# A change to a kernel

A Trainium2 kernel in raw Bass. Each change is traced through the code before it is run; then its result is given, and at the end why.

## The inputs

From the reference program:

~~~python
kernel_name = 'mk_gnn_ffn_d1_gnn_r8_d09e81'
~~~

The reference program's inputs, by name, type and shape:

~~~text
x: float32 [384, 1024]
src: int32 [6144]
dst: int32 [6144]
edge_type_5: int32 [6144]
L0_gnn_edge_type_weights: float32 [4]
L0_gnn_wq: float32 [1024, 1024]
L0_gnn_bq: float32 [1024]
L0_gnn_wk: float32 [1024, 1024]
L0_gnn_bk: float32 [1024]
L0_gnn_wv: float32 [1024, 1024]
L0_gnn_bv: float32 [1024]
L0_gnn_wiq: float32 [1024, 1024]
L0_gnn_biq: float32 [1024]
L0_gnn_wik: float32 [1024, 1024]
L0_gnn_bik: float32 [1024]
L0_gnn_wiv: float32 [1024, 1024]
L0_gnn_biv: float32 [1024]
L0_gnn_wo: float32 [1024, 1024]
L0_gnn_bo: float32 [1024]
L0_ffn_ln_g: float32 [1024]
L0_ffn_ln_b: float32 [1024]
L0_ffn_router_w: float32 [1024, 8]
L0_ffn_eg: float32 [8, 1024]
L0_ffn_eb: float32 [8, 1024]
L0_ffn_W1: float32 [8, 1024, 512]
L0_ffn_b1: float32 [8, 512]
L0_ffn_W2: float32 [8, 1024, 512]
L0_ffn_b2: float32 [8, 512]
L0_ffn_Wo: float32 [8, 512, 1024]
L0_ffn_bo: float32 [8, 1024]
~~~

## The kernel

This version passes the check below. Parts that the changes do not touch are left out, as marked.

~~~python
from contextlib import ExitStack, contextmanager
import numpy as np
import concourse.bass as bass
from concourse import mybir
from concourse.alu_op_type import AluOpType as ALU
F32 = mybir.dt.float32
F32R = mybir.dt.float32r
F16 = mybir.dt.float16
I32 = mybir.dt.int32
U32 = mybir.dt.uint32
ACT = mybir.ActivationFunctionType
AX = mybir.AxisListType.X
P = 128
N = 384
NT = N // P
D = 1024
KT = D // P
HEADS = 16
HD = D // HEADS
EDGES = 6144
EG = EDGES // P
NE = 8
# ... lines 23 to 28 left out
CW = 512
CE = CK * CW
GNN_CHUNKS = 7 * 4
EXP_CHUNKS = 6
CAP = P
# ... lines 34 to 36 left out
def expert_order():
    order = []
    for e in range(NE + 1):
        if e < NE:
            order += [(e, 0), (e, 1), (e, 2), (e, 3)]
        if e > 0:
# ... lines 43 to 49 stand in the diff
LNB_FREE = OUT_LAST + 8
XF_FREE = LNB_FREE + 1
UP_LAST = CHUNKS - 5
SLOT = [c % 3 for c in range(OUT_LAST)] + [4] + [(3, 0, 1, 2, 4)[j % 5] for j in range(len(EXPERT_ORDER))]
# ... lines 54 to 62 stand in the diff
    return max((p for p in range(c) if RAW[p] == RAW[c]), default=None)
def raw_loads(c):
    return sum(1 for p in range(c + 1) if RAW[p] == RAW[c])
def gnn_ffn(nc, x, src, dst, ety, srcb, dstb, ew, wg, bcols, bo, lng, lnb, lnbc_in, rw, egc, ebc, wf, b1, b2, be, out):
    ctx = ExitStack()
    with ctx:
        def sem(name):
            return ctx.enter_context(nc.semaphore(name))
        def psum(name, shape, dt=F32):
            return ctx.enter_context(nc.psum_tensor(name, shape, dt))
        def sb(stack, name, shape, dt):
            return stack.enter_context(nc.sbuf_tensor(name, shape, dt))
        raw = sb(ctx, "raw", [P, 3, CE], F32)
        hi = [sb(ctx, f"hi{s}", [P, CE], F32R) for s in range(3)]
        lo = [sb(ctx, f"lo{s}", [P, CE], F32R) for s in range(3)]
# ... lines 78 to 80 left out
        gnn = ExitStack()
        with gnn:
# ... lines 83 to 86 left out
            v_hi = sb(gnn, "v_hi", [P, NT, D], F32R)
            v_lo = sb(gnn, "v_lo", [P, NT, D], F32R)
            mask8 = sb(gnn, "mask8", [P, NT, N], F32)
            with ExitStack() as early:
                xin = sb(early, "xin", [P, NT, D], F32)
                src_i = sb(early, "src_i", [P, 2, PIECE * P], I32)
                dst_i = sb(early, "dst_i", [P, 2, PIECE * P], I32)
                keyb = sb(early, "keyb", [P, PIECE * P], F32)
                eqt = sb(early, "eqt", [P, 2, WIN * P], F32)
# ... lines 96 to 108 left out
        with ExitStack() as ffn:
            xres = sb(ffn, "xres", [P, NT, D], F32)
            raw5 = sb(ffn, "raw5", [P, CE], F32)
            lngb, lnbb = raw5[:, 0:D], raw5[:, D:2 * D]
            x2sg = sb(ffn, "x2sg", [P, 2 * CW], F32)
            x2c, sg, bob = x2sg[:, 0:CW], x2sg[:, CW:2 * CW], x2sg[:, 0:D]
            with ExitStack() as last:
                yg = sb(last, "yg", [P, 2 * NT, D], F32)
            xg = sb(ffn, "xg", [P, 2, D], F32)
            xg_hi = sb(ffn, "xg_hi", [P, 2, KT, P], F32R)
            xg_lo = sb(ffn, "xg_lo", [P, 2, KT, P], F32R)
            hi.append(sb(ffn, "hi3", [P, CE], F32R))
            lo.append(sb(ffn, "lo3", [P, CE], F32R))
# ... lines 122 to 131 stand in the diff
            xf, u = xfb[:, 0:NT, :], xfb[:, NT, :]
            brow = sb(ffn, "brow", [48, 2 * D], F32R)
            with ExitStack() as router:
                xft = sb(router, "xft", [P, KT, P], F32)
            raws += [raw5[:, :], xfb[:, NT - 1:NT + 1, :].rearrange("p a d -> p (a d)")]
            hh = sb(ffn, "hh", [P, CW], F32)
            with ExitStack() as router2:
# ... lines 139 to 141 left out
            rws = sb(ffn, "rws", [P, KT, NE], F32)
# ... lines 143 to 146 left out
            r3 = sb(ffn, "r3", [P, 10, NT], F32)
# ... lines 148 to 153 left out
            most = sb(ffn, "most", [P, 1], I32)
            over_cols = sb(ffn, "over_cols", [P, 2, KT], F32)
            lnbc, bw = over_cols[:, 0, :], over_cols[:, 1, :]
            rows_u = sb(ffn, "rows_u", [P, 2, NT], U32)
# ... lines 158 to 160 left out
        zbuf = nc.dram_tensor("z_rows", (N, D), F32, kind="Internal").ap()
        ybuf = nc.dram_tensor("y_rows", (LAST[0] * CAP, D), F32, kind="Internal").ap()
        mbuf = nc.dram_tensor("mask_rows", (N * N + WIN * P, 1), F32, kind="Internal").ap()
        mask_rows = mbuf[0:N * N, :].rearrange("(t p j) o -> p t (j o)", t=NT, p=P)
        ps = psum("ps", [P, 8, CW])
# ... lines 166 to 172 stand in the diff
        stats_ready, rstd_ready, pool_chain = sem("stats_ready"), sem("rstd_ready"), sem("pool_chain")
        normed, x_turned, x_hi, x_lo = sem("normed"), sem("x_turned"), sem("x_hi"), sem("x_lo")
        dve_chain, act_chain = sem("dve_chain"), sem("act_chain")
        bank_hi, group_evacuated = sem("bank_hi"), sem("group_evacuated")
        types_ready, base_filled, base_ready, base_stored = sem("types_ready"), sem("base_filled"), sem("base_ready"), sem("base_stored")
        places_ready, scattered, mask_in = sem("places_ready"), sem("scattered"), sem("mask_in")
        score_ready, score_max, exp_done, normalised = (
            sem("score_ready"), sem("score_max"), sem("exp_done"), sem("normalised"))
        first_inverse, first_normalised = sem("first_inverse"), sem("first_normalised")
        p_turned, at_hi_done, at_lo_done = sem("p_turned"), sem("at_hi_done"), sem("at_lo_done")
        o_ready, o_hi_done, o_lo_done = sem("o_ready"), sem("o_hi_done"), sem("o_lo_done")
        proj_ready, resid_in = sem("proj_ready"), sem("resid_in")
        stored = sem("stored")
        ffn_in, rows_in, ffn_consts, rows_ready = sem("ffn_in"), sem("rows_in"), sem("ffn_consts"), sem("rows_ready")
        resid_ready, var_ready, fr_ready, z_ready = sem("resid_ready"), sem("var_ready"), sem("fr_ready"), sem("z_ready")
        xf_turned, xft_ready, logits_ready, z_stored = sem("xf_turned"), sem("xft_ready"), sem("logits_ready"), sem("z_stored")
        gap_ready, gates_ready, sel_ready, pos_ready = sem("gap_ready"), sem("gates_ready"), sem("sel_ready"), sem("pos_ready")
        slot_oh_ready, tok_summed, tok_ready, rows_u_ready = sem("slot_oh_ready"), sem("tok_summed"), sem("tok_ready"), sem("rows_u_ready")
# ... lines 191 to 198 stand in the diff
        slot_gates, y_half, y_hi_done, y_lo_done = sem("slot_gates"), sem("y_half"), sem("y_hi_done"), sem("y_lo_done")
        rows_scaled, tile_added, last_summed, out_ready = sem("rows_scaled"), sem("tile_added"), sem("last_summed"), sem("out_ready")
# ... lines 201 to 207 stand in the diff
        def f0(e):
            return GNN_CHUNKS + 6 * e - 2
        def up_chunks(e):
            return f0(e) + (2 if e == 0 else 0)
# ... lines 212 to 223 left out
        last_rows = raws[RAW[UP_LAST]][:, 0:2 * NT * P].rearrange("p (e t s) -> p e t s", e=2, t=NT)
        last_slots = hi[SLOT[UP_LAST]][:, D:D + 2 * NT * P].rearrange("p (e t s) -> p e t s", e=2, t=NT)
        y_hi = [hi[SLOT[c]][:, 0:D] for c in (UP_LAST, UP_LAST + 1)]
        y_lo = [lo[SLOT[c]][:, 0:D] for c in (UP_LAST, UP_LAST + 1)]
        slot_gate = r3[:, 7, 0:2]
        lg, eq, ranked, oh1, gates, oh2, pos, tmp, posm, over_gate = (r8[:, j, :, :] for j in range(10))
# ... lines 230 to 235 left out
        def x_bank(t, half):
            return B[4 * half + t]
# ... lines 238 to 244 stand in the diff
            tokens = engine.value_load(most[0:1, 0:1])
            with engine.If(tokens > CAP):
                with engine.Fori(0, NE) as e:
                    yield e
                if at_end is not None:
                    engine.wait_ge(*at_end)
        block = ctx.enter_context(nc.Block())
        @block.sync
        def _(sp):
            xv = x.rearrange("(t p) d -> p t d", p=P)
            for t in range(NT):
                sp.dma_start(xin[:, t, :], xv[:, t, :]).then_inc(x_in[t], 16)
            def load(c):
                if raw_before(c) is not None:
                    wait_lo(sp, raw_before(c))
                srcw = wg[c] if c < GNN_CHUNKS else wf[EXPERT_ORDER[c - GNN_CHUNKS][0], EXPERT_ORDER[c - GNN_CHUNKS][1]]
                sp.dma_start(raws[RAW[c]], srcw).then_inc(raw_ready[RAW[c]], 16)
            for c in range(GNN_CHUNKS + 2):
                load(c)
                if c == 3:
                    sp.wait_ge(base_ready, 1)
                    sp.dma_start(mask_rows, mask8[:, :, :]).then_inc(base_stored, 16)
            sp.wait_ge(score_ready, NT * HEADS)
            for t in range(NT):
                sp.dma_start(xres[:, t, :], xv[:, t, :]).then_inc(resid_in, 16)
            for a, b in ((bob, bo), (lngb, lng), (lnbb, lnb)):
                sp.dma_start(a, b.partition_broadcast(P)).then_inc(resid_in, 16)
            for a, b in ((rws[:, :, :], rw), (lnbc, lnbc_in), (egb[:, 0, :, :], egc), (egb[:, 1, :, :], ebc)):
                sp.dma_start(a, b).then_inc(ffn_in, 16)
            sp.wait_ge(rows_in, 1)
# ... lines 275 to 286 stand in the diff
            stores = 0
            for c in range(LNB_FREE, CHUNKS):
                if stores < LAST[0] and c == min(f0(stores + 2) + 8, CHUNKS - 1):
                    y_store(stores, stores % 2)
                    stores += 1
                if c == XF_FREE:
                    sp.wait_ge(sel_set, 1)
                load(c)
            with crowded(sp, at_end=(over_added, NE * (NT - 1))) as e:
                sp.wait_ge(over_expert, e + 1)
                sp.wait_ge(over_sel, e + 1)
                for j in range(EXP_CHUNKS):
                    if j >= 3:
                        sp.wait_ge(over_w_lo, e * EXP_CHUNKS + (j - 2))
                    sp.dma_start(raws[j % 3], wf[bass.ds(e, 1), j].rearrange("o p c -> (o p) c")).then_inc(over_raw[j % 3], 16)
                for j, a in enumerate((egc, ebc)):
                    sp.dma_start(over_cols[:, j, :], a[:, bass.ds(e, 1), :].rearrange("p o k -> p (o k)")).then_inc(over_cols_in, 16)
                for t in range(1, NT):
                    if t > 1:
                        sp.wait_ge(over_turned, e * (NT - 1) + (t - 1))
                    sp.dma_start(xg[:, 1, :], zbuf[t * P:(t + 1) * P, :]).then_inc(over_z_in, 16)
            for n in range(2 * NT):
                rows, cut = slice(n % NT * P, (n % NT + 1) * P), slice(n // NT * CW, (n // NT + 1) * CW)
                sp.wait_ge(out_ready, n + 1)
                sp.dma_start(out[rows, cut], xres[:, n % NT, cut]).then_inc(stored, 16)
            sp.wait_ge(stored, 16 * 2 * NT)
        @block.gpsimd
        def _(pool):
            chain = [0]
            def link(ins):
                chain[0] += 1
                ins.then_inc(pool_chain, 1)
                pool.wait_ge(pool_chain, chain[0])
# ... lines 320 to 359 left out
            pool.iota(r8[:, 11, :, :], pattern=[[0, NT], [CAP, NE]], base=0, channel_multiplier=0,
                      allow_small_or_imprecise_dtypes=True).then_inc(ffn_consts, 1)
            for h in range(HEADS):
                pool.wait_ge(first_inverse, h + 1)
                pool.tensor_scalar(pr[:, h % 2, 0, :], pr[:, h % 2, 0, :], rinv[:, h % 2, 0:1], None,
                                   ALU.mult).then_inc(first_normalised, 1)
            def add_bias(t):
                pool.tensor_tensor(xres[:, t, :], xres[:, t, :], bob, ALU.add).then_inc(resid_ready, 1)
# ... lines 368 to 370 left out
            pool.memset(brow_f[:, :], 0.0).then_inc(rows_in, 1)
            for t in range(1, NT):
                add_bias(t)
            for t in range(NT):
                pool.wait_ge(var_ready, 2 * t + 1)
                pool.tensor_tensor(fr[:, t, 4:5], fr[:, t, 0:1], halfneg, ALU.pow).then_inc(fr_ready, 1)
# ... lines 377 to 385 stand in the diff
                                        in_offset=bass.IndirectOffsetOnAxis(ap=rows_u[:, j, t:t + 1], axis=0)).then_inc(y_rows_in[j][t], 16)
            def gather_tokens(e, par):
                pool.indirect_dma_start(out=xg[:, par, :], out_offset=None, in_=zbuf[:, :],
                                        in_offset=bass.IndirectOffsetOnAxis(ap=slot_tok[:, e:e + 1], axis=0)).then_inc(gathered[par], 16)
# ... lines 390 to 400 left out
            for e in range(NE):
# ... lines 402 to 404 left out
                if e == NE - 1:
                    pool.wait_ge(rows_u_ready, 1)
                    pool.wait_ge(y_stored[0], 16 * 3)
# ... lines 408 to 416 stand in the diff
                        gather_rows(n)
                    for n in (4, 5):
                        t, j = GATHERS[n]
                        pool.wait_ge(rows_scaled, n - 3)
                        ins = pool.tensor_tensor(xres[:, t, :], xres[:, t, :], yg[:, YG_SLOT[n], :], ALU.add)
# ... lines 422 to 424 left out
                if 1 <= e < NE - 2:
                    pool.wait_ge(chunk_used, f0(e) + 5)
                    select(e + 2, (e + 2) % 3)
        @block.scalar
        def _(act):
            for j, a in enumerate((src, dst, ety)):
# ... lines 431 to 438 left out
            def split_hi(c):
                act.wait_ge(raw_ready[RAW[c]], 16 * raw_loads(c))
                if before(c):
                    act.wait_ge(chunk_used, before(c))
                act.activation(hi[SLOT[c]][:, :], raws[RAW[c]], ACT.Copy).then_inc(hi_done, 1)
            chain = [0]
            def link(ins):
                chain[0] += 1
                ins.then_inc(act_chain, 1)
                act.wait_ge(act_chain, chain[0])
# ... lines 449 to 484 left out
            for h in range(HEADS + 2):
                if h >= 2:
                    o, rows = h - 2, slice(HD * (h % 2), HD * (h % 2) + HD)
# ... lines 488 to 499 left out
            split_hi(GNN_CHUNKS)
# ... lines 501 to 511 left out
            act.activation(r3[:, 8, :], r3[:, 7, :], ACT.Sigmoid)
            act.activation(r3[:, 9, :], r3[:, 7, :], ACT.Sigmoid, scale=-1.0).then_inc(gates_ready, 1)
            def scale_tokens(e, par):
                for a in range(2):
                    if e == 0 and a == 1:
                        act.wait_ge(dve_scaled, 1)
                        act.sem_inc(xg_scaled, 1)
                        act.activation(xg_hi[:, par, 4:8, :].rearrange("p k n -> p (k n)"), xg[:, par, CW:D], ACT.Copy).then_inc(xg_hi_done, 1)
# ... lines 520 to 522 left out
                        ins = act.activation(xg[:, par, k * P:(k + 1) * P], B[5 + a][:, (k % 4) * P:(k % 4 + 1) * P],
                                             ACT.Identity, scale=egb[:, 0, e, k:k + 1], bias=egb[:, 1, e, k:k + 1])
                    ins.then_inc(xg_scaled, 1)
# ... lines 526 to 534 stand in the diff
            scale_tokens(0, 0)
            for e in range(NE):
                nxt = [k if FIRST <= k < CHUNKS else None for k in range(f0(e) + 3, f0(e) + 9)]
                if e:
                    turned_hi(e - 1, (e - 1) % 2)
# ... lines 540 to 546 stand in the diff
                    if k:
                        split_hi(k)
            turned_hi(NE - 1, (NE - 1) % 2)
# ... lines 550 to 556 left out
            act.wait_ge(most_ready, 1)
            for n in (4, 5):
                t, j = GATHERS[n]
                act.wait_ge(y_rows_in[j][t], 16)
                act.activation(yg[:, YG_SLOT[n], :], yg[:, YG_SLOT[n], :], ACT.Copy, scale=r3[:, 8 + j, t:t + 1]).then_inc(rows_scaled, 1)
# ... lines 562 to 566 left out
            with crowded(act) as e:
                act.wait_ge(over_expert, e + 1)
                for j in range(EXP_CHUNKS):
                    act.wait_ge(over_raw[j % 3], e * 32 + 16 * (j // 3 + 1))
                    act.activation(hi[j][:, :], raws[j % 3], ACT.Copy).then_inc(over_w_hi, 1)
                act.wait_ge(over_cols_in, e * 32 + 32)
                for t in range(1, NT):
                    step = e * (NT - 1) + t
                    act.wait_ge(over_turned, step)
                    for k in range(KT):
                        ins = act.activation(xg[:, 0, k * P:(k + 1) * P], B[5 + k // 4][:, (k % 4) * P:(k % 4 + 1) * P],
                                             ACT.Identity, scale=over_cols[:, 0, k:k + 1], bias=over_cols[:, 1, k:k + 1])
                    ins.then_inc(over_scaled, 1)
# ... lines 580 to 586 stand in the diff
        def _(dve):
            chain = [0]
            def link(ins):
                chain[0] += 1
                ins.then_inc(dve_chain, 1)
                dve.wait_ge(dve_chain, chain[0])
            def split_lo(c):
                dve.wait_ge(hi_done, c + 1)
                dve.tensor_tensor(lo[SLOT[c]][:, :], raws[RAW[c]], f32(hi[SLOT[c]][:, :]), ALU.subtract).then_inc(lo_done, 1)
# ... lines 596 to 600 left out
            def x_norm(t):
                dve.wait_ge(rstd_ready, t + 1)
                dve.tensor_scalar(xin[:, t, :], xin[:, t, :], mv[:, t, 0:1], rs[:, 3 + t:4 + t], ALU.subtract, ALU.mult).then_inc(normed, 1)
            def x_rest(n):
                half, t = X_HALVES[n]
                dve.wait_ge(x_hi, n + 1)
                cut = (slice(None), slice(CK * half, CK * (half + 1)), slice(t * P, (t + 1) * P))
                dve.tensor_tensor(xt_lo[cut], x_bank(t, half).rearrange("p (k n) -> p k n", k=CK),
                                  f32(xt_hi[cut]), ALU.subtract).then_inc(x_lo, 1)
# ... lines 610 to 615 left out
            split_lo(0)
            for n in range(2 * NT):
                x_rest(n)
            split_lo(1)
            def evac(i):
                m, h = HALVES[i]
                group = i
                n0 = sum(NT if NAMES[HALVES[j][0]] == "v2" else 4 for j in range(i))
                if NAMES[m] == "v2":
                    for t in range(NT):
                        dve.wait_ge(bank_hi, n0 + t + 1)
                        cut = (slice(None), t, slice(h * CW, (h + 1) * CW))
                        ins = dve.tensor_tensor(v_lo[cut], banks(group)[t][:, :], f32(v_hi[cut]), ALU.subtract)
# ... lines 629 to 661 left out
            def duplicates(q):
# ... lines 663 to 677 left out
                dve.tensor_tensor(bits[:, 1, part], colf[:, 2, part], colf[:, 3, part], ALU.add).then_inc(places_ready, 1)
# ... lines 679 to 687 left out
            def maxima(h):
                if h >= 2:
                    dve.wait_ge(p_turned, NT * (h - 1))
                for i in range(NT):
                    dve.wait_ge(score_ready, NT * h + i + 1)
                    dve.tensor_tensor_reduce(out=pr[:, h % 2, i, :], in0=B[i][:, 0:N], in1=mask8[:, i, :],
                                             scale=-SCALE8, scalar=BIG, op0=ALU.add, op1=ALU.min,
                                             accum_out=negmax[:, h % 2, i:i + 1]).then_inc(score_max, 1)
            def normalise(h):
                dve.wait_ge(exp_done, NT * (h + 1))
                link(dve.reciprocal(rinv[:, h % 2, 1:NT], rsum[:, h % 2, 1:NT]))
                for i in range(1, NT):
                    dve.tensor_scalar(pr[:, h % 2, i, :], pr[:, h % 2, i, :], rinv[:, h % 2, i:i + 1], None,
                                      ALU.mult).then_inc(normalised, 1)
# ... lines 702 to 707 left out
            for h in range(HEADS + 2):
                if h + 1 < HEADS:
                    maxima(h + 1)
                if h >= 2:
                    o, rows = h - 2, slice(HD * (h % 2), HD * (h % 2) + HD)
                    dve.wait_ge(o_hi_done, o + 1)
                    dve.scalar_tensor_tensor(out=t_lo[rows, o // 2, :], in0=B[6 + h % 2][rows, 0:N],
                                             scalar=gbias[rows, 1, o // 2:o // 2 + 1], in1=f32(t_hi[rows, o // 2, :]),
                                             op0=ALU.add, op1=ALU.subtract).then_inc(o_lo_done, 1)
                if h == 3:
                    split_lo(OUT_LAST - 1)
                if h < HEADS:
                    for j in range(NT):
# ... lines 721 to 723 left out
                        dve.tensor_tensor(at_lo[:, h % 2, j, :], B[3 + j][:, 0:N], f32(at_hi[:, h % 2, j, :]),
                                          ALU.subtract).then_inc(at_lo_done, 1)
                if h + 1 < HEADS:
# ... lines 727 to 736 stand in the diff
                link(ins)
                link(dve.bn_aggr(to, stat.rearrange("p a b -> p (a b)")))
            def centre(t, h):
                cut = slice(h * CW, (h + 1) * CW)
                dve.scalar_tensor_tensor(out=u[:, cut], in0=xres[:, t, cut], scalar=fmv[:, t, 0:1], in1=lngb[:, cut],
                                         op0=ALU.subtract, op1=ALU.mult).then_inc(u_ready, 1)
            def scale_logits(t):
                link(dve.scalar_tensor_tensor(out=lg[:, t, :], in0=LOGITS[t], scalar=fr[:, t, 4:5], in1=bw,
                                              op0=ALU.mult, op1=ALU.add))
            for t in range(NT):
                dve.wait_ge(resid_ready, t + 1)
                for h in range(2):
                    cut = slice(h * CW, (h + 1) * CW)
                    dve.wait_ge(proj_ready, 2 * t + h + 1)
                    link(dve.tensor_tensor(xres[:, t, cut], xres[:, t, cut], B[2 * t + h], ALU.add))
# ... lines 752 to 755 left out
                    dve.wait_ge(xf_turned, 2 * t)
                centre(t, 0)
# ... lines 758 to 763 stand in the diff
                                              op0=ALU.mult, op1=ALU.add))
# ... lines 765 to 776 stand in the diff
                return v.unsqueeze(2).to_broadcast([P, NT, NE])
            def largest(values, top, onehot):
                link(dve.tensor_reduce(top, values, AX, ALU.max))
                link(dve.tensor_tensor(eq, values, wide(top), ALU.is_equal))
                link(dve.tensor_tensor(ranked, eq, order, ALU.mult))
                link(dve.tensor_reduce(mx, ranked, AX, ALU.max))
                link(dve.tensor_tensor(onehot, ranked, wide(mx), ALU.is_equal))
            dve.wait_ge(ffn_consts, 6)
            dve.wait_ge(logits_ready, NT)
            scale_logits(NT - 1)
            largest(lg, m1, oh1)
            link(dve.scalar_tensor_tensor(out=gates, in0=oh1, scalar=NEG, in1=lg, op0=ALU.mult, op1=ALU.add))
            largest(gates, m2, oh2)
            dve.tensor_tensor(sel16[:, :, :], oh1, oh2, ALU.add).then_inc(sel_ready, 1)
            dve.tensor_tensor(r3[:, 7, :], m1, m2, ALU.subtract).then_inc(gap_ready, 1)
            dve.wait_ge(sel_ready, 1)
            link(dve.tensor_scalar(tmp, sel16[:, :, :], -1024.0, 1024.0, ALU.mult, ALU.add))
            dve.wait_ge(pos_ready, 1)
            link(dve.tensor_copy(pos, B[3][:, 0:NT * NE].rearrange("p (t e) -> p t e", t=NT)))
            link(dve.tensor_tensor(posm, pos, tmp, ALU.add))
            for e in range(NE):
                for t in range(NT):
                    ins = dve.tensor_scalar(slot_oh[:, e, t, :], slots16[:, :], posm[:, t, e:e + 1], None, ALU.is_equal)
                ins.then_inc(slot_oh_ready, 1)
# ... lines 801 to 828 stand in the diff
                    dve.wait_ge(xg_hi_done, 2 * e + a + 1)
                    dve.tensor_tensor(xg_lo[:, par, half, :].rearrange("p k n -> p (k n)"), xg[:, par, a * CW:(a + 1) * CW],
                                      f32(xg_hi[:, par, half, :]).rearrange("p k n -> p (k n)"), ALU.subtract).then_inc(xg_lo_done, 1)
            def hidden_lo(e, par):
                dve.wait_ge(ht_hi_done, e + 1)
                dve.tensor_tensor(ht_lo[:, par, :, :].rearrange("p k n -> p (k n)"), B[2],
                                  f32(ht_hi[:, par, :, :]).rearrange("p k n -> p (k n)"), ALU.subtract).then_inc(ht_lo_done, 1)
            def store_y(e, par):
                dve.wait_ge(chunk_used, f0(e + 1) + 6 if e < NE - 1 else CHUNKS)
# ... lines 838 to 842 left out
            for k in range(4, 8):
                ins = dve.tensor_scalar(xg[:, 0, k * P:(k + 1) * P], B[6][:, (k % 4) * P:(k % 4 + 1) * P],
                                        egb[:, 0, 0, k:k + 1], egb[:, 1, 0, k:k + 1], ALU.mult, ALU.add)
            ins.then_inc(dve_scaled, 1)
            tokens_lo(0, 0)
# ... lines 848 to 854 stand in the diff
                    store_y(e - 2, e % 2)
                if nxt[0]:
                    split_lo(nxt[0])
                if e == NE - 1:
                    wait_lo(dve, UP_LAST)
                    for j in range(2):
                        for t in range(NT):
                            ins = dve.tensor_scalar(last_rows[:, j, t, :], slots16[:, :], posm[:, t, LAST[j]:LAST[j] + 1], None, ALU.is_equal)
                    ins.then_inc(last_oh, 1)
                if nxt[1]:
                    split_lo(nxt[1])
                dve.wait_ge(chunk_used, up_chunks(e) + 2)
                if e:
                    dve.wait_ge(h_ready, e)
# ... lines 869 to 886 stand in the diff
                link(dve.scalar_tensor_tensor(out=xres[:, t, :], in0=yg[:, YG_SLOT[n], :], scalar=r3[:, 8 + j, t:t + 1],
                                              in1=xres[:, t, :], op0=ALU.mult, op1=ALU.add))
            def y_rest(e, cut):
                dve.scalar_tensor_tensor(out=y_lo[e][:, cut], in0=y[:, e, cut], scalar=slot_gate[:, e:e + 1], in1=f32(y_hi[e][:, cut]),
                                         op0=ALU.mult, op1=ALU.subtract).then_inc(y_lo_done, 1)
# ... lines 892 to 898 left out
            y_rest(0, slice(0, D))
            add_rows(3)
            dve.wait_ge(chunk_used, CHUNKS)
            halves = [slice(0, CW), slice(CW, D)]
# ... lines 903 to 907 left out
            for half in range(2):
                for t in range(NT):
# ... lines 910 to 912 left out
                    dve.tensor_tensor(xres[:, t, halves[half]], xres[:, t, halves[half]], B[SUM_BANKS[t][half]],
                                      ALU.add).then_inc(out_ready, 1)
            dve.wait_ge(out_ready, 2 * NT)
            with crowded(dve) as e:
                dve.tensor_copy(fr[:, :, 7:8], over_gate[:, :, bass.ds(e, 1)])
                dve.tensor_copy(selx[:, 0, :], sels[:, bass.ds(e, 1)].to_broadcast([48, P])).then_inc(over_sel, 1)
                dve.wait_ge(over_sel, e + 1)
                for j in range(EXP_CHUNKS):
                    dve.wait_ge(over_w_hi, e * EXP_CHUNKS + (j + 1))
                    dve.tensor_tensor(lo[j][:, :], raws[j % 3], f32(hi[j][:, :]), ALU.subtract).then_inc(over_w_lo, 1)
                for t in range(1, NT):
                    step = e * (NT - 1) + t
                    dve.wait_ge(over_hi, step)
                    dve.tensor_tensor(xg_lo[:, 0, :, :].rearrange("p k n -> p (k n)"), xg[:, 0, :],
# ... lines 927 to 937 stand in the diff
                                      f32(ht_hi[:, 0, :, :]).rearrange("p k n -> p (k n)"), ALU.subtract).then_inc(over_h_lo, 1)
# ... lines 939 to 945 stand in the diff
        @block.tensor
        def _(pe):
            def three(o, a, b, first, last):
                for n, (s, m) in enumerate(((0, 0), (0, 1), (1, 0))):
# ... lines 950 to 964 left out
            def weight(c, k, cut=slice(0, CW)):
                w = slice(k * CW + cut.start, k * CW + cut.stop)
                return hi[SLOT[c]][:, w], lo[SLOT[c]][:, w]
            def half(i):
# ... lines 969 to 972 left out
                for part in range(2):
# ... lines 974 to 980 left out
                    for kk in range(CK):
                        k = CK * part + kk
                        if NAMES[m] == "v2":
                            for t in range(NT):
                                tok = slice(t * P, (t + 1) * P)
                                ins = three(banks(group)[t][:, :], (act_hi[:, k, tok], act_lo[:, k, tok]), weight(c, kk),
                                            k == 0, k == KT - 1)
                        else:
                            for b in range(4):
                                ins = three(banks(group)[b][:, 0:N], weight(c, kk, slice(b * P, (b + 1) * P)),
                                            (act_hi[:, k, :], act_lo[:, k, :]), k == 0, k == KT - 1)
                    ins.then_inc(chunk_used, 1)
            def scores(h):
                rows = slice(HD * (h % 2), HD * (h % 2) + HD)
                for i in range(NT):
                    if h > 0:
                        pe.wait_ge(score_max, 3 * (h - 1) + i + 1)
                    tok = slice(i * P, (i + 1) * P)
# ... lines 999 to 1009 left out
            def attend(h):
                if h >= 2:
                    pe.wait_ge(o_lo_done, h - 1)
                pair = slice((h // 2) * P, (h // 2 + 1) * P)
# ... lines 1014 to 1025 left out
            for h in range(HEADS + 1):
                if h < HEADS:
                    turn(h)
                if h >= 1:
                    attend(h - 1)
# ... lines 1031 to 1036 stand in the diff
                        if t:
                            pe.wait_ge(xft_ready, 2 * (t - 1) + k // 4 + 1)
                    ins = pe.transpose(B[6 + k // 4][:, (k % 4) * P:(k % 4 + 1) * P], u[:, k * P:(k + 1) * P], ident[:, :])
# ... lines 1040 to 1047 left out
            for t in range(NT):
                tok = slice(t * P, (t + 1) * P)
                for h in range(2):
                    for k in range(KT):
# ... lines 1052 to 1055 left out
                        elif k == 2 and h == 1:
                            router(t - 1)
                        ins = three(B[2 * t + h], (t_hi[:, k, tok], t_lo[:, k, tok]), weight(24 + 2 * h + k // CK, k % CK),
                                    k == 0, k == KT - 1)
# ... lines 1060 to 1066 stand in the diff
            keep_busy(4)
            router(NT - 1)
            keep_busy(12)
# ... lines 1070 to 1086 left out
            def turn_tokens(e, par):
                pe.wait_ge(gathered[par], 16 * (e // 2 + 1))
# ... lines 1089 to 1094 left out
            def up(bank, e, par, c, cols):
                pe.matmul(bank, selx[0:40, e % 3, :], brow[0:40, cols], start=True, stop=False)
# ... lines 1097 to 1103 left out
            def down(e, par, c):
                pe.wait_ge(ht_lo_done, e + 1)
                if e:
                    pe.wait_ge(y_ready, e)
                for part in range(2):
                    cols = slice(D + part * CW, D + (part + 1) * CW)
# ... lines 1110 to 1115 left out
            def turn_hidden(e):
                pe.wait_ge(h_ready, e + 1)
                if e:
                    pe.wait_ge(ht_lo_done, e)
                for k in range(HT):
                    ins = pe.transpose(B[2][:, k * P:(k + 1) * P], hh[:, k * P:(k + 1) * P], ident[:, :])
                ins.then_inc(h_turned, 1)
            turn_tokens(0, 0)
            pe.wait_ge(rows_ready, 1)
            for e in range(NE):
# ... lines 1126 to 1128 left out
                if e:
                    pe.wait_ge(x2_clipped, e)
# ... lines 1131 to 1133 left out
                if e:
                    pe.wait_ge(h_ready, e)
# ... lines 1136 to 1172 left out
            with crowded(pe) as e:
                pe.wait_ge(over_sel, e + 1)
                pe.wait_ge(over_w_lo, e * EXP_CHUNKS + EXP_CHUNKS)
                for t in range(1, NT):
                    step = e * (NT - 1) + t
# ... lines 1178 to 1183 left out
                    pe.wait_ge(over_lo, step)
                    over_sum(B[1], xg_hi, xg_lo, KT, 0, slice(CW, 2 * CW))
                    over_sum(B[0], xg_hi, xg_lo, KT, 2, slice(0, CW)).then_inc(over_up, 1)
                    pe.wait_ge(over_h, step)
# ... lines 1188 to 1190 left out
                    pe.wait_ge(over_h_lo, step)
                    over_sum(B[3], ht_hi, ht_lo, HT, 4, slice(D, D + CW))
                    over_sum(B[4], ht_hi, ht_lo, HT, 5, slice(D + CW, 2 * D)).then_inc(over_down, 1)
# ... lines 1194 to 1228 left out
~~~

## The check

Each version is built for the chip and then run in the instruction-level simulator with its race detector on. The run must end, and the outputs must be finite and agree with the reference within bounds. A version can fail by a data race, a semaphore race, a deadlock, NaN or inf, wrong values, a read of memory that it has not written, or a refusal by the build. The simulator fills memory that was never written with NaN and refuses most reads of bytes that still belong to an earlier tile.

## Change 1, to the kernel above

~~~diff
--- before.py
+++ after.py
@@ -43,7 +43,6 @@
             order += [(e - 1, 4), (e - 1, 5)]
     return order
 EXPERT_ORDER = expert_order()
-LO_ON_POOL = (1, 4)
 CHUNKS = GNN_CHUNKS + len(EXPERT_ORDER)
 RAWS = 7
 OUT_LAST = GNN_CHUNKS - 1
@@ -54,9 +53,6 @@
 RAW = [c % 3 if c < OUT_LAST else (c - OUT_LAST) % 5 if c < LNB_FREE else (5, 6, 3, 4, 0, 1, 2)[(c - LNB_FREE) % RAWS] for c in range(CHUNKS)]
 FIRST = GNN_CHUNKS + 5
 LAST = (NE - 2, NE - 1)
-POOL_LO = {c for c in range(FIRST, CHUNKS - 3) if (c - FIRST) % 6 in LO_ON_POOL} | {CHUNKS - 2}
-def nth(c):
-    return sum(1 for k in range(c + 1) if (k in POOL_LO) == (c in POOL_LO))
 def before(c):
     return max((p + 1 for p in range(c) if SLOT[p] == SLOT[c]), default=0)
 def raw_before(c):
@@ -122,10 +118,9 @@
             with ExitStack() as over:
                 over_wo_hi, over_wo_lo = sb(over, "over_wo_hi", [P, CE], F32R), sb(over, "over_wo_lo", [P, CE], F32R)
             raws = [raw[:, j, :] for j in range(3)] + [sb(ffn, f"raw{s}", [P, CE], F32)[:, :] for s in (3, 4)]
+            brow_f = raws[4][0:48, :]
             hi += [sb(ffn, "hi4", [P, CE], F32R), over_wo_hi]
             lo += [sb(ffn, "lo4", [P, CE], F32R), over_wo_lo]
-            with ExitStack() as rowbuild:
-                brow_f = sb(rowbuild, "brow_f", [48, 2 * D], F32)
             with ExitStack() as experts:
                 y = sb(experts, "y", [P, 2, D], F32)
             xfb = sb(ffn, "xfb", [P, NT + 1, D], F32)
@@ -166,7 +161,6 @@
         B = [ps[:, i, :] for i in range(8)]
         raw_ready = [sem(f"raw_ready{s}") for s in range(RAWS)]
         hi_done, lo_done, chunk_used = sem("hi_done"), sem("lo_done"), sem("chunk_used")
-        pool_lo_done = sem("pool_lo_done")
         x_in = [sem(f"x_in{t}") for t in range(NT)]
         edges_in, bias_in, keys_in = sem("edges_in"), sem("bias_in"), [sem("keys_in0"), sem("keys_in1")]
         consts_ready = sem("consts_ready")
@@ -191,8 +185,8 @@
         u_ready, bw_ready, dve_scaled = sem("u_ready"), sem("bw_ready"), sem("dve_scaled")
         gathered, sel_set = [sem("gathered0"), sem("gathered1")], sem("sel_set")
         xg_turned, xg_scaled, xg_hi_done, xg_lo_done = sem("xg_turned"), sem("xg_scaled"), sem("xg_hi_done"), sem("xg_lo_done")
-        x2_clipped, sig_done, h_ready, h_turned, ht_hi_done, ht_lo_done = (
-            sem("x2_clipped"), sem("sig_done"), sem("h_ready"), sem("h_turned"), sem("ht_hi_done"), sem("ht_lo_done"))
+        x2_clipped, silu_done, h_ready, h_turned, ht_hi_done, ht_lo_done = (
+            sem("x2_clipped"), sem("silu_done"), sem("h_ready"), sem("h_turned"), sem("ht_hi_done"), sem("ht_lo_done"))
         y_ready, y_stored = sem("y_ready"), [sem("y_stored0"), sem("y_stored1")]
         y_rows_in = [[sem(f"y_rows_in{j}_{t}") for t in range(NT)] for j in range(2)]
         last_oh, last_oh_turned, last_oh_ready = sem("last_oh"), sem("last_oh_turned"), sem("last_oh_ready")
@@ -201,7 +195,7 @@
         most_ready, over_raw, over_cols_in = sem("most_ready"), [sem(f"over_raw{s}") for s in range(3)], sem("over_cols_in")
         over_w_hi, over_w_lo, over_expert, over_z_in = sem("over_w_hi"), sem("over_w_lo"), sem("over_expert"), sem("over_z_in")
         over_sel, over_turned, over_hi, over_lo = sem("over_sel"), sem("over_turned"), sem("over_hi"), sem("over_lo")
-        over_up, over_clipped, over_sig, over_h = sem("over_up"), sem("over_clipped"), sem("over_sig"), sem("over_h")
+        over_up, over_clipped, over_silu, over_h = sem("over_up"), sem("over_clipped"), sem("over_silu"), sem("over_h")
         over_scaled, over_h_turned, over_h_hi, over_h_lo, over_down, over_added = (
             sem("over_scaled"), sem("over_h_turned"), sem("over_h_hi"), sem("over_h_lo"), sem("over_down"), sem("over_added"))
         over_dve = sem("over_dve")
@@ -238,7 +232,7 @@
         def f32(ap):
             return ap.bitcast(F32)
         def wait_lo(engine, c):
-            engine.wait_ge(pool_lo_done if c in POOL_LO else lo_done, nth(c))
+            engine.wait_ge(lo_done, c + 1)
         @contextmanager
         def crowded(engine, at_end=None):
             engine.wait_ge(most_ready, 1)
@@ -275,12 +269,16 @@
             for r in (0, 32):
                 for a, cut in ((b1, slice(0, CW)), (b2, slice(CW, 2 * CW)), (be, slice(D, 2 * D))):
                     sp.dma_start(brow_f[r:r + NE, cut], a).then_inc(ffn_in, 16)
-            for c in (GNN_CHUNKS + 2, GNN_CHUNKS + 3):
+            for c in (GNN_CHUNKS + 2, GNN_CHUNKS + 4, GNN_CHUNKS + 5):
                 load(c)
+            sp.wait_ge(rows_ready, 1)
+            load(GNN_CHUNKS + 3)
             for t in range(NT):
                 sp.wait_ge(z_ready, t + 1)
                 sp.dma_start(zbuf[t * P:(t + 1) * P, :], xf[:, t, :]).then_inc(z_stored, 16)
-                load(GNN_CHUNKS + 4 + t)
+                if t == 1:
+                    load(GNN_CHUNKS + 6)
+            sp.wait_ge(gathered[0], 16)
             def y_store(e, par):
                 sp.wait_ge(y_ready, e + 1)
                 sp.dma_start(ybuf[e * CAP:(e + 1) * CAP, :], y[:, par, :]).then_inc(y_stored[par], 16)
@@ -377,9 +375,6 @@
                 pool.wait_ge(var_ready, 2 * t + 2)
                 link(pool.tensor_tensor(fr[:, t, 6:7], fr[:, t, 1:2], halfneg, ALU.pow))
                 pool.tensor_tensor(fr[:, t, 5:6], fr[:, t, 3:4], fr[:, t, 6:7], ALU.mult).then_inc(fr_ready, 1)
-            def split_lo(c):
-                pool.wait_ge(hi_done, c + 1)
-                pool.tensor_tensor(lo[SLOT[c]][:, :], raws[RAW[c]], f32(hi[SLOT[c]][:, :]), ALU.subtract).then_inc(pool_lo_done, 1)
             def gather_rows(n):
                 t, j = GATHERS[n]
                 pool.indirect_dma_start(out=yg[:, YG_SLOT[n], :], out_offset=None, in_=ybuf[:, :],
@@ -408,9 +403,6 @@
                     pool.wait_ge(y_stored[1], 16 * 3)
                     for n in range(3):
                         gather_rows(n)
-                for c in range(f0(e) + 3, min(f0(e) + 9, CHUNKS)):
-                    if c in POOL_LO:
-                        split_lo(c)
                 if e == NE - 1:
                     pool.wait_ge(chunk_used, up_chunks(e) + 4)
                     for n in range(3, 6):
@@ -526,9 +518,9 @@
                     act.wait_ge(xg_scaled, 2 * e + a + 1)
                     act.activation(xg_hi[:, par, 4 * a:4 * a + 4, :].rearrange("p k n -> p (k n)"), xg[:, par, a * CW:(a + 1) * CW],
                                    ACT.Copy).then_inc(xg_hi_done, 1)
-            def sigmoid(e):
+            def silu(e):
                 act.wait_ge(x2_clipped, e + 1)
-                act.activation(sg[:, :], x2c[:, :], ACT.Sigmoid).then_inc(sig_done, 1)
+                act.activation(sg[:, :], x2c[:, :], ACT.Silu).then_inc(silu_done, 1)
             def turned_hi(e, par):
                 act.wait_ge(h_turned, e + 1)
                 act.activation(ht_hi[:, par, :, :].rearrange("p k n -> p (k n)"), B[2], ACT.Copy).then_inc(ht_hi_done, 1)
@@ -540,7 +532,7 @@
                 for k in nxt[0:3]:
                     if k:
                         split_hi(k)
-                sigmoid(e)
+                silu(e)
                 if e + 1 < NE:
                     scale_tokens(e + 1, (e + 1) % 2)
                 for k in nxt[3:6]:
@@ -580,7 +572,7 @@
                     act.wait_ge(over_scaled, step)
                     act.activation(xg_hi[:, 0, :, :].rearrange("p k n -> p (k n)"), xg[:, 0, :], ACT.Copy).then_inc(over_hi, 1)
                     act.wait_ge(over_clipped, step)
-                    act.activation(sg[:, :], x2c[:, :], ACT.Sigmoid).then_inc(over_sig, 1)
+                    act.activation(sg[:, :], x2c[:, :], ACT.Silu).then_inc(over_silu, 1)
                     act.wait_ge(over_h_turned, step)
                     act.activation(ht_hi[:, 0, :, :].rearrange("p k n -> p (k n)"), B[2], ACT.Copy).then_inc(over_h_hi, 1)
         @block.vector
@@ -727,10 +719,6 @@
                     normalise(h + 1)
             split_lo(OUT_LAST)
             split_lo(GNN_CHUNKS)
-            dve.wait_ge(ffn_in, 16 * 10)
-            link(dve.tensor_copy(brow[:, :], brow_f[:, :]))
-            dve.tensor_tensor(brow[32:48, :], brow_f[32:48, :], f32(brow[32:48, :]), ALU.subtract).then_inc(rows_ready, 1)
-            dve.wait_ge(rows_ready, 1)
             def both_stats(src, stat, to):
                 for h in range(2):
                     ins = dve.bn_stats(stat[:, h, :], src[:, h * CW:(h + 1) * CW])
@@ -758,6 +746,11 @@
                 link(dve.tensor_scalar(a, v, EPS, EPS, ALU.add, ALU.mult))
                 dve.tensor_tensor(b, a, v, ALU.add).then_inc(var_ready, 1)
                 centre(t, 1)
+                if t == NT - 1:
+                    dve.wait_ge(bw_ready, 1)
+                    link(dve.tensor_copy(bw, B[2][:, NE:2 * NE]))
+                    for r in range(NT - 1):
+                        scale_logits(r)
                 dve.wait_ge(u_ready, 2 * t + 2)
                 dve.wait_ge(fr_ready, 2 * t + 1)
                 link(dve.scalar_tensor_tensor(out=xf[:, t, :], in0=u[:, :], scalar=fr[:, t, 4:5], in1=lnbb[:, :],
@@ -765,12 +758,12 @@
                 both_stats(xf[:, t, :], xstat[:, t, :, :], fmv[:, t, 2:4])
                 link(dve.tensor_scalar(fr[:, t, 3:4], fmv[:, t, 2:3], -1.0, None, ALU.mult))
                 dve.tensor_scalar(fr[:, t, 1:2], fmv[:, t, 3:4], EPS, None, ALU.add).then_inc(var_ready, 1)
-                if t < NT - 1:
-                    split_lo(GNN_CHUNKS + 1 + t)
-            dve.wait_ge(bw_ready, 1)
-            link(dve.tensor_copy(bw, B[2][:, NE:2 * NE]))
-            for t in range(NT - 1):
-                scale_logits(t)
+                if t == 0:
+                    dve.wait_ge(ffn_in, 16 * 10)
+                    link(dve.tensor_copy(brow[:, :], brow_f[:, :]))
+                    dve.tensor_tensor(brow[32:48, :], brow_f[32:48, :], f32(brow[32:48, :]), ALU.subtract).then_inc(rows_ready, 1)
+                elif t == 1:
+                    split_lo(GNN_CHUNKS + 1)
             order, first_row = r8[:, 10, :, :], r8[:, 11, :, :]
             m1, m2, mx = r3[:, 0, :], r3[:, 1, :], r3[:, 2, :]
             def wide(v):
@@ -801,28 +794,30 @@
                 if e < 2:
                     dve.wait_ge(tok_summed, e + 1)
                     dve.tensor_copy(slot_tok[:, e:e + 1], TOK_BANK[e][:, e:e + 1]).then_inc(tok_ready, 1)
-            early = (slice(None), slice(None), slice(0, LAST[0]))
-            for j, oh in enumerate((oh1, oh2)):
-                link(dve.tensor_tensor(tmp[early], oh[early], pos[early], ALU.mult))
-                link(dve.tensor_reduce(r3[:, 5, :], tmp[early], AX, ALU.add))
-                link(dve.tensor_tensor(tmp[early], oh[early], first_row[early], ALU.mult))
-                link(dve.tensor_reduce(r3[:, 6, :], tmp[early], AX, ALU.add))
-                link(dve.scalar_tensor_tensor(out=r3[:, 3 + j, :], in0=r3[:, 5, :], scalar=float(CAP - 1),
-                                              in1=r3[:, 6, :], op0=ALU.min, op1=ALU.add))
-            dve.tensor_copy(rows_u[:, :, :], r3[:, 3:5, :]).then_inc(rows_u_ready, 1)
-            dve.wait_ge(gates_ready, 1)
-            link(dve.tensor_tensor(over_gate, oh1, wide(r3[:, 8, :]), ALU.mult))
-            link(dve.tensor_tensor(tmp, oh2, wide(r3[:, 9, :]), ALU.mult))
-            link(dve.tensor_tensor(tmp, tmp, over_gate, ALU.add))
-            link(dve.scalar_tensor_tensor(out=over_gate, in0=pos, scalar=float(CAP), in1=tmp, op0=ALU.is_ge, op1=ALU.mult))
-            link(dve.scalar_tensor_tensor(out=gates, in0=pos, scalar=float(CAP), in1=tmp, op0=ALU.is_lt, op1=ALU.mult))
-            for j, oh in enumerate((oh1, oh2)):
-                link(dve.tensor_tensor(tmp[early], oh[early], gates[early], ALU.mult))
-                link(dve.tensor_reduce(r3[:, 8 + j, :], tmp[early], AX, ALU.add))
-            link(dve.tensor_reduce(r3[:, 2, 0:1], B[3][:, NT * NE:(NT + 1) * NE], AX, ALU.max))
-            dve.tensor_copy(most[:, :], r3[:, 2, 0:1]).then_inc(most_ready, 1)
+            dve.tensor_reduce(r3[:, 2, 0:1], B[3][:, NT * NE:(NT + 1) * NE], AX, ALU.max)
             dve.wait_ge(tok_summed, NE)
             dve.tensor_copy(slot_tok[:, 2:NE], B[7][:, 2:NE]).then_inc(tok_ready, 1)
+            split_lo(FIRST - 3)
+            def gate_columns():
+                early = (slice(None), slice(None), slice(0, LAST[0]))
+                for j, oh in enumerate((oh1, oh2)):
+                    link(dve.tensor_tensor(tmp[early], oh[early], pos[early], ALU.mult))
+                    link(dve.tensor_reduce(r3[:, 5, :], tmp[early], AX, ALU.add))
+                    link(dve.tensor_tensor(tmp[early], oh[early], first_row[early], ALU.mult))
+                    link(dve.tensor_reduce(r3[:, 6, :], tmp[early], AX, ALU.add))
+                    link(dve.scalar_tensor_tensor(out=r3[:, 3 + j, :], in0=r3[:, 5, :], scalar=float(CAP - 1),
+                                                  in1=r3[:, 6, :], op0=ALU.min, op1=ALU.add))
+                dve.tensor_copy(rows_u[:, :, :], r3[:, 3:5, :]).then_inc(rows_u_ready, 1)
+                dve.wait_ge(gates_ready, 1)
+                link(dve.tensor_tensor(over_gate, oh1, wide(r3[:, 8, :]), ALU.mult))
+                link(dve.tensor_tensor(tmp, oh2, wide(r3[:, 9, :]), ALU.mult))
+                link(dve.tensor_tensor(tmp, tmp, over_gate, ALU.add))
+                link(dve.scalar_tensor_tensor(out=over_gate, in0=pos, scalar=float(CAP), in1=tmp, op0=ALU.is_ge, op1=ALU.mult))
+                link(dve.scalar_tensor_tensor(out=gates, in0=pos, scalar=float(CAP), in1=tmp, op0=ALU.is_lt, op1=ALU.mult))
+                for j, oh in enumerate((oh1, oh2)):
+                    link(dve.tensor_tensor(tmp[early], oh[early], gates[early], ALU.mult))
+                    link(dve.tensor_reduce(r3[:, 8 + j, :], tmp[early], AX, ALU.add))
+                dve.tensor_copy(most[:, :], r3[:, 2, 0:1]).then_inc(most_ready, 1)
             def tokens_lo(e, par):
                 for a in range(2):
                     half = slice(4 * a, 4 * a + 4)
@@ -848,7 +843,7 @@
             split_lo(FIRST - 2)
             split_lo(FIRST - 1)
             for e in range(NE):
-                nxt = [k if FIRST <= k < CHUNKS and k not in POOL_LO else None for k in range(f0(e) + 3, f0(e) + 9)]
+                nxt = [k if FIRST <= k < CHUNKS else None for k in range(f0(e) + 3, f0(e) + 9)]
                 if e:
                     hidden_lo(e - 1, (e - 1) % 2)
                 if e >= 2:
@@ -869,18 +864,21 @@
                 dve.tensor_scalar(x2c[:, :], B[1], 20.0, -20.0, ALU.min, ALU.max).then_inc(x2_clipped, 1)
                 if nxt[2]:
                     split_lo(nxt[2])
-                dve.wait_ge(sig_done, e + 1)
-                link(dve.tensor_tensor(sg[:, :], x2c[:, :], sg[:, :], ALU.mult))
                 if e + 1 < NE:
                     tokens_lo(e + 1, (e + 1) % 2)
+                if nxt[3]:
+                    split_lo(nxt[3])
+                dve.wait_ge(silu_done, e + 1)
                 dve.wait_ge(chunk_used, up_chunks(e) + 4)
                 if e:
                     dve.wait_ge(h_turned, e)
                 link(dve.tensor_tensor(hh[:, :], B[0], sg[:, :], ALU.mult))
                 dve.tensor_scalar(hh[:, :], hh[:, :], 10000.0, -10000.0, ALU.min, ALU.max).then_inc(h_ready, 1)
-                for k in nxt[3:6]:
+                for k in nxt[4:6]:
                     if k:
                         split_lo(k)
+                if e == 0:
+                    gate_columns()
             def add_rows(n):
                 t, j = GATHERS[n]
                 dve.wait_ge(y_rows_in[j][t], 16)
@@ -927,11 +925,9 @@
                                       f32(xg_hi[:, 0, :, :]).rearrange("p k n -> p (k n)"), ALU.subtract).then_inc(over_lo, 1)
                     dve.wait_ge(over_up, step)
                     dve.tensor_scalar(x2c[:, :], B[1], 20.0, -20.0, ALU.min, ALU.max).then_inc(over_clipped, 1)
-                    dve.wait_ge(over_sig, step)
-                    dve.tensor_tensor(sg[:, :], x2c[:, :], sg[:, :], ALU.mult).then_inc(over_dve, 1)
-                    dve.wait_ge(over_dve, e * (3 * (NT - 1)) + (3 * t - 2))
+                    dve.wait_ge(over_silu, step)
                     dve.tensor_tensor(hh[:, :], B[0], sg[:, :], ALU.mult).then_inc(over_dve, 1)
-                    dve.wait_ge(over_dve, e * (3 * (NT - 1)) + (3 * t - 1))
+                    dve.wait_ge(over_dve, e * (2 * (NT - 1)) + (2 * t - 1))
                     dve.tensor_scalar(hh[:, :], hh[:, :], 10000.0, -10000.0, ALU.min, ALU.max).then_inc(over_h, 1)
                     dve.wait_ge(over_h_hi, step)
                     dve.tensor_tensor(ht_lo[:, 0, :, :].rearrange("p k n -> p (k n)"), B[2],
@@ -939,7 +935,7 @@
                     dve.wait_ge(over_down, step)
                     dve.tensor_scalar(y[:, 0, :].rearrange("p (a n) -> p a n", a=2), ps[:, 3:5, :], 10000.0, -10000.0,
                                       ALU.min, ALU.max).then_inc(over_dve, 1)
-                    dve.wait_ge(over_dve, e * (3 * (NT - 1)) + 3 * t)
+                    dve.wait_ge(over_dve, e * (2 * (NT - 1)) + 2 * t)
                     dve.scalar_tensor_tensor(out=xres[:, t, :], in0=y[:, 0, :], scalar=fr[:, t, 7:8],
                                              in1=xres[:, t, :], op0=ALU.mult, op1=ALU.add).then_inc(over_added, 1)
                     dve.wait_ge(over_added, step)
@@ -1031,6 +1027,8 @@
                 if h + 2 < HEADS:
                     scores(h + 2)
             def router(t):
+                if t == 0:
+                    pe.wait_ge(ffn_in, 16 * 10)
                 for k in range(KT):
                     if k % 4 == 0:
                         pe.wait_ge(u_ready, 2 * t + k // 4 + 1)
@@ -1060,7 +1058,6 @@
                         if t == NT - 1 and (h, k) in ((0, CK), (1, 0), (1, CK - 1)):
                             ins.then_inc(chunk_used, 1)
                     ins.then_inc(proj_ready, 1)
-            pe.wait_ge(ffn_in, 16 * 10)
             for k in range(KT):
                 ins = pe.matmul(B[2][:, NE:2 * NE], lnbc[:, k:k + 1].to_broadcast([P, P]), rws[:, k, :], start=k == 0, stop=k == KT - 1)
             ins.then_inc(bw_ready, 1)
~~~

### Trace

1. Hunks in order.
 - `LO_ON_POOL`, `POOL_LO`, `nth` and `pool_lo_done` go; `wait_lo` becomes `lo_done >= c + 1`.
 - `brow_f` moves from its own slot (shared with `y` and `xfb`) to `raws[4][0:48, :]`.
 - `sig_done` and `over_sig` become `silu_done` and `over_silu`.
 - SP loads chunks 30, 32, 33, waits `rows_ready`, loads 31, loads 34 at t = 1, then waits `gathered[0]`.
 - Pool loses `split_lo`; ACT uses Silu.
 - DVE moves the brow build to t = 0, the split of 29 to t = 1, the split of 30 after `slot_tok`, the bw copy and logits 0, 1 into t = 2, and `gate_columns` to the end of e = 0. It drops the `sg` multiplies and renumbers `over_dve`.
 - PE moves its `ffn_in` wait into `router(0)`.

2. Constants. There are 28 + 48 chunks, so CHUNKS = 76, OUT_LAST = 27, LNB_FREE = 35, FIRST = 33, UP_LAST = 71. RAW: 27→0, 28→1, 29→2, 30→3, 31→4, 32→0, 33→1, 34→2, 35→5, 36→6. SLOT: 27→4, 28→3, 29→0, 30→1, 31→2, 32→4, 33→3.

3. Does `lo_done` equal c + 1 after chunk c? DVE now splits 28 before the t loop, 29 at t = 1, 30 by `split_lo(FIRST - 3)`, then 31 and 32. At e = 0, `nxt` covers 29..34 with only 33 and 34 kept, both in `nxt[4:6]`. At e = 1 it is 35..40: 35, 36, 37, then 38 from `nxt[3]`, then 39, 40. At e = 7 it is 71..75 and a None. Each chunk appears once, ascending, all on DVE. The count agrees.

4. `brow_f` space and shape: raw4 is [128, 2048] fp32 and 2*D = 2048, so the slice is exact. The removed tile was closed at once and its place went to `y` and `xfb`, so no other address moves.

5. Who else touches raw4 before chunk 31? Chunk 31 is the first chunk with RAW 4. Pool memsets it (`rows_in`), SP waits `rows_in` 1, then six DMAs bring `ffn_in` to 16 * 10 with the four earlier ones. DVE waits 160, copies with `link`, and the subtract increments `rows_ready`. SP has `sp.wait_ge(rows_ready, 1)` before `load(GNN_CHUNKS + 3)`. That wait orders both reads of `brow_f` before the overwrite.

6. Could the memset hit a live GNN buffer under raw4? Lines 83-86 and 368-370 are left out, so the overlap and Pool's exact wait are not printed. The printed part: before the change, `load(31)` wrote the same bytes, after SP's `score_ready` wait and `rows_in`. The memset follows Pool's head loop, and `add_bias` reads `xres` and `bob`, filled by DMAs SP issues after that same `score_ready` wait. No printed conflict appears; some uncertainty stays here.

7. SP waits as a cycle? `load(32)` needs lo of 27 and `load(33)` needs lo of 28; both are split before the t loop. `rows_ready` comes at DVE t = 0, which needs `resid_ready`, `proj_ready` and `fr_ready`, none of which needs chunk 31. `load(34)` needs lo of 29, split at DVE t = 1 after that trip's xf work. `split_hi(29)` sits in unseen ACT lines, but the former DVE split at t = 0 demanded it even earlier. Per raw slot the load order is unchanged, so `raw_loads` holds.

8. `sp.wait_ge(gathered[0], 16)`: the gather for expert 0 needs the z rows, all stored by then, and `tok_ready`. Before `tok_ready` DVE splits only 28 and 29, already loaded. Chunks 35 and up are needed only from e = 1. No cycle is found.

9. Moving DVE's `ffn_in` wait removes its cover for `rws` in `router(0)`, because `u_ready` used to follow it. PE's new wait at t == 0 precedes every router. ACT's and DVE's `egb` reads come after that or DVE's own wait at t = 0. PE stalls there on ten DMAs, of which only the six for `brow_f` wait for `rows_in`, and Pool's memset does not depend on later PE work.

10. `u` now gets written without the earlier brow phase. Its bytes no longer hold `brow_f`, so the old order is not needed. The first `centre` still follows `resid_ready` 1 and the `proj_ready` waits.

11. bw in t = 2: PE issues the B[2] matmul after projection t = 2 and `router(1)`, and before `router(2)`. DVE's wait follows `centre(2, 1)`, so `u_ready` 6 is already on its way. `router(1)` needs only `u_ready` 4. No deadlock arises. B[2]'s earlier projection reading at t = 1 precedes `u_ready` 3, which `router(1)` waits for. After `bw_ready`, PE's DVE gates are `u_ready`, given before the copy in both versions, and then `sel_ready`, given after these reads in both, so the set of PE writes beside these PSUM reads does not grow. `fr[:, r, 4:5]` for r = 0, 1 was awaited in earlier trips.

12. Rows maximum: the reduce of B[3] into `r3[:, 2, 0:1]` now carries no link. Its only reader is the `most` copy in `gate_columns`, past many DVE instructions whose semaphores were awaited. `mx` has no reader in between. The B[3] read still precedes the last `tok_ready`, and `tok_summed` 2 has been awaited.

13. Late `gate_columns`: `pos`, `oh1`, `oh2` are kept by the printed code between; `posm` is a separate plane. `rows_u_ready` is wanted by Pool at e = 7, `most_ready` by ACT after its expert loop and by `crowded`. ACT gave `gates_ready` before its own expert loop. Delay to e = 0's end therefore starves none of the printed waits.

14. Expert loop with `nxt[3]` before the hidden product, trip e = 1: DVE waits `chunk_used` 34, clips, splits 37, does `tokens_lo(2)`, splits 38. ACT's `split_hi(38)` follows `scale_tokens(2)` and needs `before(38)` = 34, already reached; raw 4 was freed by lo 31. Then `silu_done` 2 and `chunk_used` 36 need chunks 34, 35, already split. At e = 7, chunk 74 needs `chunk_used` 70, awaited already by DVE, and SP's blocking `y_store(5)` is at c = 75, needing only `store_y(5)` at that trip's start. It moves forward.

15. Silu data: `sg` is written by ACT only. Its next write needs `x2_clipped`, issued after DVE waits `h_ready` e, so `hh`'s read is done. `x2c` is rewritten after DVE waited `silu_done`. x·sigmoid(x) equals the removed multiply. The Trainium skill's ScalarE page lists Silu among the activation functions, with operands of the usual form.

16. Overflow: `over_dve` gets two increments per t: hh, then the y clip. Waits are 4e + 2t - 1 and 4e + 2t, giving 1, 2, 3, 4 for e = 0. They match, and each wait follows its own increment.

17. Removed names: no printed line still uses `POOL_LO`, `nth`, `sig_done` or `over_sig`; left-out lines cannot be checked.

18. Weighing: no printed line produces a fault. The riskiest new access is raw4 serving as `brow_f` before chunk 31; `sp.wait_ge(rows_ready, 1)` before that load closes it, with the unseen Pool wait before the memset as the remaining doubt. The forecast is a pass.

Verdict before the run: it passes the check (chance of passing: 79 in 100).

### Result

The version passed the check. It also gave the right result on a Trainium2 chip.

## Why change 1 passed

A near version failed with a data race:

~~~text
RaceCondition: Single-core race (core 0)
READ(rws) without proper synchronization with prior op WRITE(rws) that updates ffn_in to 16, but this READ only waited on ffn_in >= 0. The prior op is SDMA packets on HWDGE queue of SP (qSPDynamicHW) engines 0,1,2,3,4,5,6,7,8,9,10,11,12,13,14,15 (#40 on engine 0).
Prior Instruction I-121 :  SP DMACopy out=[dt.float32@rws_set:[[64, 128], [1, 64]]] in=[dt.float32@in_rw_set:[[64, 128], [1, 64]]] queue=qSPDynamicHW mode=Copy oob_is_err=True cce_op=AluOpType.bypass single_packet=False ant_dge_precooked=True  update:S[ffn_in]+=16
[cut]
~~~

From that version to this one:

~~~diff
--- before.py
+++ after.py
@@ -1028,4 +1028,6 @@
                     scores(h + 2)
             def router(t):
+                if t == 0:
+                    pe.wait_ge(ffn_in, 16 * 10)
                 for k in range(KT):
                     if k % 4 == 0:
@@ -1057,5 +1059,4 @@
                             ins.then_inc(chunk_used, 1)
                     ins.then_inc(proj_ready, 1)
-            pe.wait_ge(ffn_in, 16 * 10)
             for k in range(KT):
                 ins = pe.matmul(B[2][:, NE:2 * NE], lnbc[:, k:k + 1].to_broadcast([P, P]), rws[:, k, :], start=k == 0, stop=k == KT - 1)
~~~

The easiest place to break was `router(0)`. Before the change DVE ran `dve.wait_ge(ffn_in, 16 * 10)` ahead of its t loop, so the `u_ready` increments that PE awaits in the router also carried the arrival of `rws`. The change moves that wait to the end of trip t = 0, after both `centre` calls have given `u_ready` 1 and 2. `router(0)` needs only those two, so they no longer say anything about the DMA.

The new lines `if t == 0:` and `pe.wait_ge(ffn_in, 16 * 10)` stand ahead of everything in `router(0)`. Ten DMAs increment `ffn_in` by 16: four after `resid_in` and six for `brow_f`. So 160 means that all ten have landed, `rws` included.

The near version kept PE's wait after the projection loop. `router(0)` and `router(1)` run inside that loop. Its message says the read of `rws` "only waited on ffn_in >= 0" against I-121. The reader is cut from the message; it is likely the logits matmul of `router(0)`, because the printed `rws` matmul stood behind the wait there too.

The rule comes from the DMA page and the message: the full completion count in its wait chain orders a read after the DMA's data, and in the near version the read of `rws` had no `ffn_in` count at all.

The trace in hindsight. The forecast was right. Step 9 decided it: it saw that the moved DVE wait had covered `rws` and that PE's new wait replaces it. Step 10 is false in "Its bytes no longer hold `brow_f`": `u` is plane 3 of `xfb`, bytes 12288 to 16383, while the old `brow_f` took 8192 bytes, planes 0 and 1, on the stacked placement that step 4 assumes. Step 15's "`sg` is written by ACT only" holds for the expert loops alone: `bob` is `x2sg[:, 0:D]` and D is 2 * CW, so SP's earlier DMA into `bob` fills the same bytes, which Pool's `add_bias` reads before the `resid_ready` counts that DVE awaits ahead of its first clip. The other numbers recount correctly. Steps 6 and 9 rested on left-out lines for Pool's order before the memset, and step 17 on left-out uses of the removed names; the pass settles these doubts for the simulator, and the chip run gave the right result.

To carry over. When a semaphore wait moves later on one engine, list the increments that used to follow it and check whether another engine relied on them for the same DMA data. If so, give that engine the full count in its wait chain before its first read, by its own wait or through an increment that another engine gives after its wait for that count.
